# A change to a kernel

A Trainium2 kernel in Tile for eight cores. Each change is traced through the code before it is run; then its result is given, and at the end why.

## The inputs

From the reference program:

~~~python
kernel_name = 'mk_xattn_ffn_d1_seqx_r8_085450'
~~~

The reference program's inputs, by name, type and shape, before any split over the cores:

~~~text
x: bfloat16 [4, 256, 256]
ctx_1024: bfloat16 [4, 256, 128]
L0_xattn_in_proj_w: bfloat16 [256, 128]
L0_xattn_conv_w: bfloat16 [256, 1, 4]
L0_xattn_conv_b: bfloat16 [256]
L0_xattn_x_proj_w: bfloat16 [40, 256]
L0_xattn_dt_proj_w: bfloat16 [256, 8]
L0_xattn_dt_proj_b: bfloat16 [256]
L0_xattn_A_log: bfloat16 [256, 16]
L0_xattn_D: bfloat16 [256]
L0_ffn_router_w: bfloat16 [64, 256]
L0_ffn_w_gate: bfloat16 [64, 128, 256]
L0_ffn_w_up: bfloat16 [64, 128, 256]
L0_ffn_w_down: bfloat16 [64, 256, 128]
~~~

## The kernel

This version passes the check below. Parts that the changes do not touch are left out, as marked.

~~~python
import ml_dtypes
import numpy as np
import concourse.bass as bass
from concourse import mybir
from concourse.masks import make_identity
from concourse.libnrt import PhysicalAddress, get_dma_mask_from_physical, logical_to_physical_core_id
ACT = mybir.ActivationFunctionType
OP = mybir.AluOpType
BF = mybir.dt.bfloat16
F32 = mybir.dt.float32
I32 = mybir.dt.int32
ENG = mybir.EngineType
CAP = 32
def input_shard_spec():
    ab = ("core_a", "core_b")
    return {
        "x": (ab, None, None),
        "ctx_1024": (ab, None, None),
        "L0_xattn_dt_proj_w": ("hbm", None),
        "L0_xattn_dt_proj_b": ("hbm",),
        "L0_xattn_A_log": ("hbm", None),
        "L0_xattn_D": ("hbm",),
    }
def route(arm, rank):
    dst = logical_to_physical_core_id(arm.logical - arm.logical % 8 + rank)
    return PhysicalAddress.from_phys(dst), get_dma_mask_from_physical(int(arm) % 128, dst)
def kernel(tc, ins, outs):
    nc = tc.nc
    V, S, G, T = nc.vector, nc.scalar, nc.gpsimd, nc.tensor
    out = outs[0]
    pid = nc.vector.partition_id()
    half = pid % 2
    other = 1 - half
# ... lines 34 to 41 left out
    c_iot = nc.inline_tensor(bf(np.tile(np.repeat(np.arange(CAP) + 1.0, 8)[None, :], (128, 1))), name="c_iot")
# ... lines 43 to 46 left out
    ) as PS:
        def sb(shape, dt, name):
            return P.tile(shape, dt, name=name)
        def bank(tag, dt=F32, bufs=None):
            return PS.tile([128, 512 if dt == F32 else 1024], dt, name=tag, tag=tag, bufs=bufs)
# ... lines 52 to 55 left out
        xp2 = sb([128, 2, 256], BF, "xp2")
# ... lines 57 to 64 left out
        E = sb([128, 2048], BF, "E")
# ... lines 66 to 72 left out
        ld = nc.sync.dma_start
        ldg = nc.gpsimd.dma_start
        ldg(out=ctx[:], in_=ins["ctx_1024"][0].rearrange("(c p) d -> p c d", p=128))
        make_identity(nc, idb[:])
        idn = idb[:]
        ones = sb([128, 1], BF, "ones")
        G.memset(ones[:], 1.0)
# ... lines 80 to 84 left out
        def warm(n, cols=512):
            dum = PS.tile([128, 512], F32, name="dum", tag="D", bufs=1)
            for _ in range(n):
                T.matmul(dum[:, 0:cols], zero[:, 0:128], zero[:, 0:cols], start=True, stop=True)
        scr = sb([128, 16], BF, "scr")
        V.memset(scr[:, bass.ds(half, 1)], 0.0)
        V.memset(scr[:, bass.ds(other, 1)], 0.0)
        warm(4)
        hT = sb([128, 259], BF, "hT")
        G.memset(hT[:, 0:3], 0.0)
        ldg(out=cbias[:], in_=ins["L0_xattn_conv_b"].rearrange("(c p) -> p c", p=128), allow_slow_non_contiguous=True)
        ldg(out=dtb[:], in_=ins["L0_xattn_dt_proj_b"].rearrange("(p o) -> p o", o=1))
        ldg(out=dsk[:], in_=ins["L0_xattn_D"].rearrange("(p o) -> p o", o=1))
        ld(out=cw[:], in_=ins["L0_xattn_conv_w"].rearrange("(c p) o k -> p c (o k)", p=128))
        ld(out=inw[:], in_=ins["L0_xattn_in_proj_w"].rearrange("(c p) d -> p c d", p=128))
        ld(out=alog[:], in_=ins["L0_xattn_A_log"][:, :])
        ld(out=dtw[:], in_=ins["L0_xattn_dt_proj_w"][:, :])
        ld(out=xp[:], in_=ins["L0_xattn_x_proj_w"][:, :])
        ld(out=rw[:], in_=ins["L0_ffn_router_w"][:, :])
        ld(out=E[:], in_=c_exp[:])
        ld(out=xp2[:], in_=ins["x"][0].rearrange("(s p) d -> p s d", s=2))
        ld(out=cst[:], in_=c_cst[:])
        ld(out=iot_[:], in_=c_iot[:])
        own = bass.ds(nc.sync.partition_id() * 8, 8)
        ld(out=wgn[:], in_=ins["L0_ffn_w_gate"][own].rearrange("e i h -> i e h"))
        ld(out=wun[:], in_=ins["L0_ffn_w_up"][own].rearrange("e i h -> i e h"))
        for c in range(2):
            ld(out=wdn[:, c], in_=ins["L0_ffn_w_down"][own, c * 128 : c * 128 + 128, :].rearrange("e p i -> p e i"))
        yg = [sb([128, 128], BF, f"yg{c}") for c in range(2)]
        yr = sb([128, 128], BF, "yr")
        xnb = sb([128, 256], BF, "xnb")
        xna = sb([128, 8, 256], BF, "xna")
        pcs = [sb([128, 8, 8], BF, f"pcs{c}") for c in range(2)]
        pcr = [sb([128, 8, 8], BF, f"pcr{c}") for c in range(2)]
        part = [[sb([128, 8, 128], BF, "pA")], [sb([128, 8, 64], BF, f"pB{j}") for j in range(2)]]
        rp = [[sb([128, 8, 128], BF, "rA")], [sb([128, 8, 64], BF, f"rB{j}") for j in range(2)]]
        fina = [sb([128, 4, 256], BF, f"fina{th}") for th in range(2)]
        spr = sb([128, 128], BF, "spr")
        spb = sb([128, 128], BF, "spb")
        spa = sb([128, 256], F32, "spa")
        G.memset(spb[:], 0.0)
        eps = sb([128, 1], F32, "eps")
        G.memset(eps[:], 1e-5)
        make_identity(nc, idf[:])
        NDA = 5
        dA = [sb([128, 2, 256], F32, f"dA{k}") for k in range(NDA)]
        for k in range(NDA):
            G.memset(dA[k][:, :, 0:1], 0.0)
        for th in range(2):
            G.memset(fina[th][:], 0.0)
        with tc.collective(
            replica_groups=[list(range(8))],
            shared_outs=[yr[:], xna[:], pcr[0][:], pcr[1][:], *[t[:] for t in rp[0] + rp[1]], spr[:], *[t[:] for t in fina]],
            sems=10,
        ) as cc:
            s_y, s_x, s_p, s_c, s_r0, s_r1, s_r2, s_s, s_f0, s_f1 = cc.sems
            def send(dst, src_of, sem, rank_of):
                for arm in tc.SwitchCoreId([ENG.Pool], n=128):
                    r = arm.logical % 8
                    to = rank_of(r)
                    if to is not None:
                        pa, mask = route(arm, to)
                        cc.remote_dma(dst(r), src_of(r), remote_sem=sem, pid=pa.pnc, routing_id=pa.rid, dma_engine_mask=mask)
            dgD = sb([128, 128], BF, "dgD")
            G.tensor_scalar(out=dgD[:], in0=idn, scalar1=dsk[:], scalar2=None, op0=OP.mult)
            S.preload_act_table_set("natural_log_exp_and_others")
            aneg = sb([128, 16], BF, "aneg")
            aexp = sb([128, 16], F32, "aexp")
            S.activation(aexp[:], alog[:], ACT.Exp)
            S.activation(aneg[:], aexp[:], ACT.Copy, scale=-1.0)
            S.preload_act_table_set("silu_and_others")
            dg = [sb([128, 4, 128], BF, f"dg{c}") for c in range(2)]
            for c in range(2):
                for k in range(4):
                    V.tensor_scalar(out=dg[c][:, k], in0=idn, scalar1=cw[:, c, k : k + 1], scalar2=None, op0=OP.mult)
            wk = sb([128, 2, 4, 128], BF, "wk")
            px = [bank("B"), bank("B")]
            pw = [bank("A"), bank("A")]
            ph = bank("T", BF)
            pt = bank("T", BF)
            dwT = sb([8, 128], BF, "dwT")
            warm(5, 128)
            T.matmul(pw[0][:], inw[:, 0], dg[0][:].rearrange("p k e -> p (k e)"), start=True, stop=True)
            for c in range(2):
                T.transpose(ph[:, c * 128 : c * 128 + 128], ctx[:, c], idn)
            T.matmul(pw[1][:], inw[:, 1], dg[1][:].rearrange("p k e -> p (k e)"), start=True, stop=True)
            T.transpose(pt[0:8, 128:256], dtw[:], idn)
            V.tensor_copy(out=hT[:, 3:259], in_=ph[:, 0:256])
            for k in range(0, 4, 2):
                V.tensor_copy(out=wk[:, 0, k : k + 2].rearrange("p k e -> p (k e)"), in_=pw[0][:, k * 128 : k * 128 + 256])
            S.activation(wk[:, 1].rearrange("p k e -> p (k e)"), pw[1][:], ACT.Copy)
            V.tensor_copy(out=dwT[:], in_=pt[0:8, 128:256])
            EA = sb([128, 2048], BF, "EA")
            def ea(eng, lo, hi):
                eng.tensor_tensor(
                    out=EA[:, lo * 16 : hi * 16].rearrange("p (d n) -> p d n", n=16),
                    in0=E[:, lo * 16 : hi * 16].rearrange("p (d n) -> p d n", n=16),
                    in1=aneg[:].unsqueeze(1).to_broadcast([128, hi - lo, 16]),
                    op=OP.mult,
                )
# ... lines 185 to 228 left out
            BC = sb([128, 2, 256], BF, "BC")
# ... lines 230 to 250 left out
            wdT = sb([128, 8, 256], BF, "wdT")
            def tr_gu(src, dst, kc, es, eng):
                p = bank("T", BF)
                n = len(es)
                for k, e in enumerate(es):
                    T.transpose(p[:, k * 128 : k * 128 + 128], src[:, e, kc * 128 : kc * 128 + 128], idn)
                evict(dst[:, kc, es[0] : es[0] + n].rearrange("p e i -> p (e i)"), p[:, 0 : n * 128], eng)
            def tr_d(q):
                p = bank("T", BF)
                for k in range(4):
                    for hc in range(2):
                        T.transpose(p[:, k * 256 + hc * 128 : k * 256 + hc * 128 + 128], wdn[:, hc, 4 * q + k], idn)
                return wdT[:, 4 * q : 4 * q + 4].rearrange("p e h -> p (e h)"), p[:]
            def evict(dst, src, eng):
                if eng == "S":
                    S.activation(dst, src, ACT.Copy)
                else:
                    V.tensor_copy(out=dst, in_=src)
            NCH = 8
            yps = PS.tile([128, 2, 128], F32, name="yps", tag="Y", bufs=1)
            state = {}
            def front(ch):
# ... lines 273 to 279 left out
                db = W.tile([128, 2, 256], BF, name="db", bufs=5)
# ... lines 281 to 284 left out
                else:
                    dU = W.tile([128, 2, 256], BF, name="dU", bufs=3)
# ... lines 287 to 290 left out
            def scan(ch):
                da, db = state[ch]
                st = W.tile([128, 2, 256], BF, name="st", bufs=5)
                for ks in (slice(0, 1), slice(1, 2)) if ch == 0 else (slice(0, 2),):
                    V.tensor_tensor_scan(
                        out=st[:, ks].rearrange("p k l -> p (k l)"), data0=da[:, ks].rearrange("p k l -> p (k l)"),
                        data1=db[:, ks].rearrange("p k l -> p (k l)"), initial=0.0, op0=OP.mult, op1=OP.add,
                    )
                state[ch] = st
            def back(ch, eng):
                m = W.tile([128, 2, 256], BF, name="m", bufs=4)
                eng.tensor_tensor(out=m[:], in0=state[ch][:], in1=BC[:, 1:2, :].to_broadcast([128, 2, 256]), op=OP.mult)
                state[ch] = m
            def back_mm(ch, last=False):
                m = state[ch]
                for k in range(2):
                    g = 2 * ch + k
                    for h in range(2):
                        T.matmul(
                            yps[:, h, 8 * g : 8 * g + 8], m[:, k, h * 128 : h * 128 + 128], s8,
                            start=False, stop=last and k == 1, skip_group_check=True,
                        )
# ... lines 313 to 358 left out
            back_mm(2)
            warm(1)
            tr_gu(wgn, wgT, 0, hi, "S")
            warm(1)
            scan(6)
            back(4, V)
            back(5, G)
            back_mm(3)
            warm(4)
            tr_gu(wgn, wgT, 1, lo, "S")
            back_mm(4)
            warm(1)
            G.tensor_tensor(out=sz[:], in0=xc[:], in1=gz[:], op=OP.mult)
            scan(7)
            back(6, V)
            prw = bank("A")
            for c in range(2):
                T.transpose(prw[:, c * 64 : c * 64 + 64], rwc[:, c * 128 : c * 128 + 128], idf[0:64, 0:64])
            rwT = sb([128, 2, 64], F32, "rwT")
            S.activation(rwT[:].rearrange("p c e -> p (c e)"), prw[:, 0:128], ACT.Copy)
            back_mm(5)
            psz = bank("A", BF)
            for h in range(2):
                T.transpose(psz[:, h * 128 : h * 128 + 128], sz[:, h * 128 : h * 128 + 128], idn)
            S.activation(szT[:], psz[:, 0:256], ACT.Copy)
            back_mm(6)
            back(7, V)
            back_mm(7, True)
            tr_gu(wgn, wgT, 1, hi, "S")
            tr_gu(wun, wuT, 0, list(range(8)), "S")
            warm(1)
            for c, h in ((1, other), (0, half)):
                V.tensor_tensor(
                    out=yg[c][:], in0=yps[:, bass.ds(h, 1), :].rearrange("p a d -> p (a d)"), in1=szT[:, bass.ds(h * 128, 128)], op=OP.mult
                )
            send(lambda r: yr[:], lambda r: yg[1][:], s_y, lambda r: r ^ 1)
            cc.wait_inc(s_y, 16, acquire=[yr[:]])
            xh = sb([128, 2, 128], F32, "xh")
            pxn = [bank("B"), bank("B")]
            st2 = sb([128, 2, 6], F32, "st2")
            x1T = sb([128, 2, 128], F32, "x1T")
            plg = PS.tile([128, 512], F32, name="plg", tag="Y", bufs=1)
            def resid(c):
                y = yr if c else yg[0]
                V.tensor_tensor(out=xh[:, c], in0=xr[:, bass.ds((other if c else half) * 128, 128)], in1=y[:], op=OP.add)
                T.transpose(pxn[c][:, 0:128], xh[:, c], idf[:])
            resid(0)
            warm(1)
            V.bn_stats(out=st2[:, 0], in_=xh[:, 0])
            resid(1)
            V.tensor_copy(out=x1T[:, 0], in_=pxn[0][:, 0:128])
            T.matmul(plg[:, 0:64], x1T[:, 0], rwT[:, 0], start=True, stop=False)
            V.bn_stats(out=st2[:, 1], in_=xh[:, 1])
            mv2 = sb([128, 2], F32, "mv2")
            rs2 = sb([128, 1], F32, "rs2")
            V.bn_aggr(out=mv2[:], in_=st2[:].rearrange("p c s -> p (c s)"))
            V.tensor_copy(out=x1T[:, 1], in_=pxn[1][:, 0:128])
            S.activation(rs2[:], mv2[:, 1:2], ACT.Ln, bias=eps[:])
            S.activation(rs2[:], rs2[:], ACT.Exp, scale=-0.5)
            T.matmul(plg[:, 0:64], x1T[:, 1], rwT[:, 1], start=False, stop=True)
            lg = plg[:, 0:64]
            tr_gu(wun, wuT, 1, list(range(8)), "S")
            wd0 = tr_d(0)
            V.tensor_scalar(
                out=xnb[:], in0=xh[:].rearrange("p c d -> p (c d)"), scalar1=mv2[:, 0:1], scalar2=rs2[:], op0=OP.subtract, op1=OP.mult
            )
            cc.remote_dma_broadcast_einops(xna[:], xnb[:], remote_sem=s_x, repeat="R t h -> S t R h")
            m8 = sb([128, 8], F32, "m8")
            V.max(out=m8[:], in_=lg)
            rep = sb([128, 64], F32, "rep")
            V.match_replace(out=rep[:], in_to_replace=m8[:], in_values=lg, imm_value=-3.0e38)
            sel = sb([128, 64], BF, "sel")
            V.tensor_tensor(out=sel[:], in0=rep[:], in1=lg, op=OP.not_equal)
            ppos = bank("A")
            T.matmul(ppos[:, 0:64], tri, sel[:], start=True, stop=True)
            T.matmul(ppos[0:1, 64:128], ones[:], sel[:], start=True, stop=True)
            cnt = sb([1, 64], F32, "cnt")
            nmx = sb([128, 1], F32, "nmx")
            V.scalar_tensor_tensor(out=nmx[:], in0=m8[:, 0:1], scalar=-1.0, in1=rs2[:], op0=OP.mult, op1=OP.mult)
            V.scalar_tensor_tensor(
                out=pcs[0][:], in0=ppos[:, 0:64].rearrange("p (s e) -> p s e", e=8), scalar=1.0,
                in1=sel[:].rearrange("p (s e) -> p s e", e=8), op0=OP.add, op1=OP.mult,
            )
            cc.remote_dma_broadcast_einops(pcr[0][:], pcs[0][:], remote_sem=s_p, rearrange="R t S e -> S t R e")
            ex = sb([128, 64], F32, "ex")
            sm = sb([128, 1], F32, "sm")
            S.activation(ex[:], lg, ACT.Exp, bias=nmx[:], scale=rs2[:], accum_out=sm[:])
            S.preload_act_table_set("silu_and_others")
            evict(*wd0, "V")
            S.activation(cnt[:], ppos[0:1, 64:128], ACT.Copy)
            V.reciprocal(out=sm[:], in_=sm[:])
            V.scalar_tensor_tensor(
                out=pcs[1][:], in0=ex[:].rearrange("p (s e) -> p s e", e=8), scalar=sm[:],
                in1=sel[:].rearrange("p (s e) -> p s e", e=8), op0=OP.mult, op1=OP.mult,
            )
            cc.remote_dma_broadcast_einops(pcr[1][:], pcs[1][:], remote_sem=s_c, rearrange="R t S e -> S t R e")
            wd1 = tr_d(1)
            warm(2)
            cc.wait_inc(s_p, 16, acquire=[pcr[0][:]])
            cc.wait_inc(s_x, 16, acquire=[xna[:]])
            cc.wait_inc(s_c, 16, acquire=[pcr[1][:]])
            oh = sb([128, 8, CAP, 8], BF, "oh")
            ohw = sb([128, 8, CAP, 8], BF, "ohw")
            xg = sb([128, 2, 2, 8, 4, CAP], BF, "xg")
            hm = sb([128, 2, 8, 4, CAP], BF, "hm")
            pwT = sb([128, 2, 8, 128], BF, "pwT")
            def onehot(r0, r1):
                rs = slice(r0, r1, 2)
                n = len(range(r0, r1, 2))
                V.tensor_tensor(
                    out=oh[:, rs], in0=iot.unsqueeze(1).to_broadcast([128, n, CAP, 8]),
                    in1=pcr[0][:, rs].unsqueeze(2).to_broadcast([128, n, CAP, 8]), op=OP.is_equal,
                )
            def onehot_w(th):
                rs = slice(th, 8, 2)
                G.tensor_tensor(
                    out=ohw[:, rs], in0=oh[:, rs], in1=pcr[1][:, rs].unsqueeze(2).to_broadcast([128, 4, CAP, 8]), op=OP.mult
                )
            def gather(k, eng):
                r = 2 * (k % 4) + k // 4
                pg = bank("BABATYDB"[k], bufs=1 if k in (5, 6) else None)
                for kc in range(2):
                    T.matmul(
                        pg[:, kc * 256 : kc * 256 + 256], xna[:, r, (kc ^ r % 2) * 128 : (kc ^ r % 2) * 128 + 128], oh[:, r].rearrange("p s e -> p (s e)"),
                        start=True, stop=True,
                    )
                src = pg[:].rearrange("p (k s e) -> p k e s", k=2, e=8)
                dst = xg[:, :, k // 4, :, k % 4, :]
                if eng == "S":
                    S.activation(dst, src, ACT.Copy)
                else:
                    V.tensor_copy(out=dst, in_=src)
            def experts(rh, qs=(0, 1)):
                for q in qs:
                    pg = bank("A")
                    pu = bank("B")
                    for wt, p in ((wgT, pg), (wuT, pu)):
                        for j in range(4):
                            e = 4 * q + j
                            for kc in range(2):
                                T.matmul(
                                    p[:, j * 128 : j * 128 + 128], wt[:, kc, e], xg[:, kc, rh, e].rearrange("p r s -> p (r s)"),
                                    start=kc == 0, stop=kc == 1,
                                )
                    sg = W.tile([128, 512], BF, name="sg", bufs=2)
                    S.activation(sg[:], pg[:], ACT.Silu)
                    V.tensor_tensor(
                        out=hm[:, rh, 4 * q : 4 * q + 4].rearrange("p e r s -> p (e r s)"), in0=sg[:], in1=pu[:], op=OP.mult
                    )
            def scatter_w(rh):
                p = bank("T", BF)
                for q in range(2):
                    for k in range(4):
                        for j in range(4):
                            o = (q * 4 + k) * 128
                            T.transpose(p[32 * j : 32 * j + 32, o : o + 128], ohw[:, 2 * k + rh, :, 4 * q + j], idn, tile_position=(0, 32 * j))
                src = p[:].rearrange("p (q k t) -> p q k t", q=2, k=4)
                if rh:
                    V.tensor_copy(out=pwT[:, :, 4 * rh : 4 * rh + 4], in_=src)
                else:
                    S.activation(pwT[:, :, 4 * rh : 4 * rh + 4], src, ACT.Copy)
            def down(r, tag, eng):
                py = bank(tag, bufs=1 if tag in "YD" else None)
                for q in range(2):
                    for j in range(4):
                        e = 4 * q + j
                        T.matmul(
                            py[32 * j : 32 * j + 32, q * 256 : q * 256 + 256], hm[:, r // 4, e, r % 4, :], wdT[:, e],
                            start=True, stop=True, tile_position=(0, 32 * j),
                        )
                ys = W.tile([128, 512], BF, name="ys", bufs=8)
                if len(eng) == 2:
                    for q in range(2):
                        evict(ys[:, q * 256 : q * 256 + 256], py[:, q * 256 : q * 256 + 256], eng[q])
                else:
                    evict(ys[:], py[:], eng)
                return ys
            def combine(th, o, w, tags, engs):
                for k, (t, eng) in enumerate(zip(tags, engs)):
                    n = 4 // len(tags)
                    pc = bank(t, bufs=1 if t in "YD" else None)
                    for b in range(n):
                        for q in range(2):
                            T.matmul(
                                pc[:, b * 2 * w : b * 2 * w + 2 * w], pwT[:, q, 4 * th + n * k + b],
                                yss[4 * th + n * k + b][:, q * 256 : q * 256 + 256].rearrange("p (c h) -> p c h", c=2)[:, :, o : o + w],
                                start=q == 0, stop=q == 1,
                            )
                    p = part[th][o // 64][:, 2 * n * k : 2 * n * k + 2 * n]
                    evict(p.rearrange("p s h -> p (s h)"), pc[:, 0 : 2 * n * w], eng)
            def exchange(th, j):
                cc.remote_dma_broadcast_einops(
                    rp[th][j][:], part[th][j][:], remote_sem=(s_r0, s_r1, s_r2)[th + j], rearrange="R t S h -> S t R h"
                )
            def total(th, j, tag):
                pf = bank(tag)
                w = 128 if th == 0 else 64
                for r in range(8):
                    T.matmul(pf[:, 0:w], idn, rp[th][j][:, r], start=r == 0, stop=r == 7)
                V.tensor_tensor(out=fina[th][:, 0, j * 64 : j * 64 + w], in0=pf[:, 0:w], in1=xres[:, th, j * 64 : j * 64 + w], op=OP.add)
            def spill(acc):
                key = sb([1, 64], F32, "key")
                eid = sb([1, 64], I32, "eid")
                top = sb([1, 32], F32, "top")
                topi = sb([1, 32], I32, "topi")
                ov = sb([1, 64], F32, "ov")
                nov = sb([1, 1], F32, "nov")
                novi = sb([1, 1], I32, "novi")
                G.iota(eid[:], pattern=[[1, 64]], base=0, channel_multiplier=0)
                V.tensor_copy(out=key[:], in_=eid[:])
                V.scalar_tensor_tensor(out=key[:], in0=cnt[:], scalar=64.0, in1=key[:], op0=OP.mult, op1=OP.add)
                for k in range(4):
                    V.max(out=top[:, 8 * k : 8 * k + 8], in_=key[:])
                    V.match_replace(out=key[:], in_to_replace=top[:, 8 * k : 8 * k + 8], in_values=key[:], imm_value=-1.0)
                V.tensor_copy(out=topi[:], in_=top[:])
                V.tensor_scalar(out=topi[:], in0=topi[:], scalar1=63, scalar2=None, op0=OP.bitwise_and)
                V.tensor_scalar(out=ov[:], in0=cnt[:], scalar1=float(CAP), scalar2=None, op0=OP.is_gt)
                V.tensor_reduce(out=nov[:], in_=ov[:], op=OP.add, axis=mybir.AxisListType.X)
                V.tensor_copy(out=novi[:], in_=nov[:])
                cov = sb([128, 64], F32, "cov")
                V.scalar_tensor_tensor(
                    out=cov[:], in0=pcs[0][:].rearrange("p s e -> p (s e)"), scalar=float(CAP), in1=pcs[1][:].rearrange("p s e -> p (s e)"),
                    op0=OP.is_gt, op1=OP.mult,
                )
                xnn = sb([128, 256], BF, "xnn")
                for c, h in enumerate((half, other)):
                    V.tensor_copy(out=xnn[:, bass.ds(h * 128, 128)], in_=xnb[:, c * 128 : c * 128 + 128])
                xnT = sb([128, 2, 128], BF, "xnT")
                p = bank("T", BF)
                for c in range(2):
                    T.transpose(p[:, c * 128 : c * 128 + 128], xnn[:, c * 128 : c * 128 + 128], idn)
                V.tensor_copy(out=xnT[:].rearrange("p c t -> p (c t)"), in_=p[:, 0:256])
                n = nc.values_load(novi[0:1, 0:1], min_val=1, max_val=31, skip_runtime_bounds_check_because="1024 pairs, over 32 each")
                ws = sb([128, 3, 256], BF, "ws")
                wsT = sb([128, 3, 2, 128], BF, "wsT")
                hs = sb([128, 128], BF, "hs")
                with tc.For_i(0, n, 1) as i:
                    e = nc.values_load(topi[0:1, bass.ds(i, 1)], min_val=0, max_val=63, skip_runtime_bounds_check_because="six bits")
                    ld(out=ws[:, 0], in_=ins["L0_ffn_w_gate"][bass.ds(e, 1)].rearrange("a i h -> i (a h)"))
                    ld(out=ws[:, 1], in_=ins["L0_ffn_w_up"][bass.ds(e, 1)].rearrange("a i h -> i (a h)"))
                    ld(
                        out=ws[:, 2].rearrange("p (c i) -> p c i", c=2),
                        in_=ins["L0_ffn_w_down"][bass.ds(e, 1)].rearrange("a (c p) i -> p (a c) i", p=128),
                    )
                    p = bank("T", BF)
                    for k in range(3):
                        for c in range(2):
                            T.transpose(p[:, (2 * k + c) * 128 : (2 * k + c) * 128 + 128], ws[:, k, c * 128 : c * 128 + 128], idn)
                    S.activation(wsT[:].rearrange("p k c i -> p (k c i)"), p[:, 0:768], ACT.Copy)
                    pg = bank("A")
                    for k in range(2):
                        for c in range(2):
                            T.matmul(pg[:, k * 128 : k * 128 + 128], wsT[:, k, c], xnT[:, c], start=c == 0, stop=c == 1)
                    S.activation(hs[:], pg[:, 0:128], ACT.Silu)
                    V.tensor_tensor(out=hs[:], in0=hs[:], in1=pg[:, 128:256], op=OP.mult)
                    py = bank("B")
                    T.matmul(py[:, 0:256], hs[:], wsT[:, 2].rearrange("p c h -> p (c h)"), start=True, stop=True)
                    V.scalar_tensor_tensor(
                        out=acc[:], in0=py[:, 0:256], scalar=cov[:, bass.ds(e, 1)], in1=acc[:], op0=OP.mult, op1=OP.add
                    )
            onehot(0, 4)
            onehot(4, 8)
            onehot_w(0)
            gather(0, "S")
            gather(1, "S")
            onehot(1, 8)
            onehot_w(1)
            for k in range(2, 8):
                gather(k, "VS"[k % 2])
            evict(*wd1, "V")
            experts(0)
            scatter_w(0)
            experts(1)
            xres = sb([128, 2, 128], F32, "xres")
            for c, h in enumerate((half, other)):
                V.tensor_tensor(
                    out=xres[:, bass.ds(h, 1), :].rearrange("p s d -> p (s d)"),
                    in0=xp2[:, bass.ds(h, 1), bass.ds(half * 128, 128)].rearrange("p s d -> p (s d)"), in1=yg[c][:], op=OP.add,
                )
            mx = sb([1, 8], F32, "mx")
            V.max(out=mx[:], in_=cnt[:])
            most = sb([1, 1], I32, "most")
            V.tensor_copy(out=most[:], in_=mx[:, 0:1])
            yss = [down(0, "Y", "S"), down(1, "D", "V"), down(2, "Y", "S"), down(3, "D", "V")]
            scatter_w(1)
            yss += [down(4, "A", "S"), down(5, "B", "V"), down(6, "A", "S"), down(7, "B", "V")]
            combine(0, 0, 128, "TY", "SV")
            exchange(0, 0)
            combine(1, 0, 64, "TD", "SV")
            exchange(1, 0)
            combine(1, 64, 64, "AB", "SV")
            exchange(1, 1)
            nmost = nc.values_load(most[0:1, 0:1], min_val=0, max_val=128, skip_runtime_bounds_check_because="a count of 128 tokens")
            with tc.If(nmost > CAP):
                V.memset(spa[:], 0.0)
                spill(spa)
                own, far = (spa[:, bass.ds(h * 128, 128)] for h in (half, other))
                xo = xres[:, bass.ds(half, 1), :].rearrange("p s d -> p (s d)")
                V.tensor_tensor(out=xo, in0=xo, in1=own, op=OP.add)
                V.tensor_copy(out=spb[:], in_=far)
            send(lambda r: spr[:], lambda r: spb[:], s_s, lambda r: r ^ 1)
            cc.wait_inc(s_s, 16, acquire=[spr[:]])
            for s_r, t in ((s_r0, rp[0][0]), (s_r1, rp[1][0]), (s_r2, rp[1][1])):
                cc.wait_inc(s_r, 16, acquire=[t[:]])
            warm(2)
            xo = xres[:, bass.ds(other, 1), :].rearrange("p s d -> p (s d)")
            V.tensor_tensor(out=xo, in0=xo, in1=spr[:], op=OP.add)
            total(0, 0, "A")
            total(1, 0, "B")
            total(1, 1, "A")
            pieces = ((0, 0, 128, s_f0), (1, 0, 64, s_f1), (1, 64, 64, s_f1))
            for arm in tc.SwitchCoreId([ENG.Pool], n=128):
                r = arm.logical % 8
                if r:
                    pa, mask = route(arm, 0)
                    for th, o, w, sem in pieces:
                        cc.remote_dma(
                            fina[th][:, r // 2, r % 2 * 128 + o : r % 2 * 128 + o + w], fina[th][:, 0, o : o + w],
                            remote_sem=sem, pid=pa.pnc, routing_id=pa.rid, dma_engine_mask=mask,
                        )
            rows = out[:, :, :].rearrange("b (s p) f -> p s b f", s=2)
            for th, sem in ((0, s_f0), (1, s_f1)):
                for arm in tc.SwitchCoreId([ENG.Pool], n=128):
                    if arm.logical % 8 == 0:
                        me = int(arm) % 128
                        n = 0
                        for r in range(1, 8):
                            src = logical_to_physical_core_id(arm.logical + r)
                            n += (1 + th) * get_dma_mask_from_physical(src, me).bit_count()
                        cc.wait_inc(sem, n, acquire=[fina[th][:]])
                nc.sync.dma_start(out=rows[:, th], in_=fina[th][:])
~~~

## The check

Each version is built for the chip and then run in the instruction-level simulator with its race detector on. The run must end, and the outputs must be finite and agree with the reference within bounds. A version can fail by a data race, a semaphore race, a deadlock, NaN or inf, wrong values, a read of memory that it has not written, or a refusal by the build. The simulator fills memory that was never written with NaN and refuses most reads of bytes that still belong to an earlier tile. Tile gives a tile its slot at its first write; tiles of one tag take their slots in the order in which the code first writes them, while other ready work may be reordered; a deadlock over slots is found when the kernel is built. The race detector takes semaphore waits and drains, with what follows from them, as order. Queue order serves between TensorE's matmuls and transposes, except in the row-tile case below; on another engine it does not order a compute instruction's write after an earlier compute instruction's read, whatever the distance. It also counts as data races, when nothing orders them, two engines on one PSUM bank and 32-partition quadrant, reads included; two matmuls from different row tiles of one tiling mode into one bank and quadrant; and two Pool instructions in which different Q7 cores both read or both write the same 16 partitions, the cores being counted from each operand's start partition. A wait on an engine's compute instruction covers its earlier compute instructions. Most reads of SBUF or PSUM bytes last written under another tensor's name are refused, padding included.

## Change 1, to the kernel above

~~~diff
--- before.py
+++ after.py
@@ -123,6 +123,7 @@
         spb = sb([128, 128], BF, "spb")
         spa = sb([128, 256], F32, "spa")
         G.memset(spb[:], 0.0)
+        G.memset(spa[:], 0.0)
         eps = sb([128, 1], F32, "eps")
         G.memset(eps[:], 1e-5)
         make_identity(nc, idf[:])
@@ -405,6 +406,12 @@
             resid(0)
             warm(1)
             V.bn_stats(out=st2[:, 0], in_=xh[:, 0])
+            xres = sb([128, 2, 128], F32, "xres")
+            for c, h in enumerate((half, other)):
+                V.tensor_tensor(
+                    out=xres[:, bass.ds(h, 1), :].rearrange("p s d -> p (s d)"),
+                    in0=xp2[:, bass.ds(h, 1), bass.ds(half * 128, 128)].rearrange("p s d -> p (s d)"), in1=yg[c][:], op=OP.add,
+                )
             resid(1)
             V.tensor_copy(out=x1T[:, 0], in_=pxn[0][:, 0:128])
             T.matmul(plg[:, 0:64], x1T[:, 0], rwT[:, 0], start=True, stop=False)
@@ -432,7 +439,6 @@
             ppos = bank("A")
             T.matmul(ppos[:, 0:64], tri, sel[:], start=True, stop=True)
             T.matmul(ppos[0:1, 64:128], ones[:], sel[:], start=True, stop=True)
-            cnt = sb([1, 64], F32, "cnt")
             nmx = sb([128, 1], F32, "nmx")
             V.scalar_tensor_tensor(out=nmx[:], in0=m8[:, 0:1], scalar=-1.0, in1=rs2[:], op0=OP.mult, op1=OP.mult)
             V.scalar_tensor_tensor(
@@ -444,8 +450,11 @@
             sm = sb([128, 1], F32, "sm")
             S.activation(ex[:], lg, ACT.Exp, bias=nmx[:], scale=rs2[:], accum_out=sm[:])
             S.preload_act_table_set("silu_and_others")
+            mx = sb([1, 8], F32, "mx")
+            V.max(out=mx[:], in_=ppos[0:1, 64:128])
+            most = sb([1, 1], I32, "most")
+            V.tensor_copy(out=most[:], in_=mx[:, 0:1])
             evict(*wd0, "V")
-            S.activation(cnt[:], ppos[0:1, 64:128], ACT.Copy)
             V.reciprocal(out=sm[:], in_=sm[:])
             V.scalar_tensor_tensor(
                 out=pcs[1][:], in0=ex[:].rearrange("p (s e) -> p s e", e=8), scalar=sm[:],
@@ -454,6 +463,72 @@
             cc.remote_dma_broadcast_einops(pcr[1][:], pcs[1][:], remote_sem=s_c, rearrange="R t S e -> S t R e")
             wd1 = tr_d(1)
             warm(2)
+            def spill(acc):
+                cnt = sb([1, 64], F32, "cnt")
+                V.tensor_copy(out=cnt[:], in_=ppos[0:1, 64:128])
+                key = sb([1, 64], F32, "key")
+                eid = sb([1, 64], I32, "eid")
+                top = sb([1, 32], F32, "top")
+                topi = sb([1, 32], I32, "topi")
+                ov = sb([1, 64], F32, "ov")
+                nov = sb([1, 1], F32, "nov")
+                novi = sb([1, 1], I32, "novi")
+                G.iota(eid[:], pattern=[[1, 64]], base=0, channel_multiplier=0)
+                V.tensor_copy(out=key[:], in_=eid[:])
+                V.scalar_tensor_tensor(out=key[:], in0=cnt[:], scalar=64.0, in1=key[:], op0=OP.mult, op1=OP.add)
+                for k in range(4):
+                    V.max(out=top[:, 8 * k : 8 * k + 8], in_=key[:])
+                    V.match_replace(out=key[:], in_to_replace=top[:, 8 * k : 8 * k + 8], in_values=key[:], imm_value=-1.0)
+                V.tensor_copy(out=topi[:], in_=top[:])
+                V.tensor_scalar(out=topi[:], in0=topi[:], scalar1=63, scalar2=None, op0=OP.bitwise_and)
+                V.tensor_scalar(out=ov[:], in0=cnt[:], scalar1=float(CAP), scalar2=None, op0=OP.is_gt)
+                V.tensor_reduce(out=nov[:], in_=ov[:], op=OP.add, axis=mybir.AxisListType.X)
+                V.tensor_copy(out=novi[:], in_=nov[:])
+                cov = sb([128, 64], F32, "cov")
+                V.scalar_tensor_tensor(
+                    out=cov[:], in0=pcs[0][:].rearrange("p s e -> p (s e)"), scalar=float(CAP), in1=pcs[1][:].rearrange("p s e -> p (s e)"),
+                    op0=OP.is_gt, op1=OP.mult,
+                )
+                xnn = sb([128, 256], BF, "xnn")
+                for c, h in enumerate((half, other)):
+                    V.tensor_copy(out=xnn[:, bass.ds(h * 128, 128)], in_=xnb[:, c * 128 : c * 128 + 128])
+                xnT = sb([128, 2, 128], BF, "xnT")
+                p = bank("T", BF)
+                for c in range(2):
+                    T.transpose(p[:, c * 128 : c * 128 + 128], xnn[:, c * 128 : c * 128 + 128], idn)
+                V.tensor_copy(out=xnT[:].rearrange("p c t -> p (c t)"), in_=p[:, 0:256])
+                n = nc.values_load(novi[0:1, 0:1], min_val=1, max_val=31, skip_runtime_bounds_check_because="1024 pairs, over 32 each")
+                ws = sb([128, 3, 256], BF, "ws")
+                wsT = sb([128, 3, 2, 128], BF, "wsT")
+                hs = sb([128, 128], BF, "hs")
+                with tc.For_i(0, n, 1) as i:
+                    e = nc.values_load(topi[0:1, bass.ds(i, 1)], min_val=0, max_val=63, skip_runtime_bounds_check_because="six bits")
+                    ld(out=ws[:, 0], in_=ins["L0_ffn_w_gate"][bass.ds(e, 1)].rearrange("a i h -> i (a h)"))
+                    ld(out=ws[:, 1], in_=ins["L0_ffn_w_up"][bass.ds(e, 1)].rearrange("a i h -> i (a h)"))
+                    ld(
+                        out=ws[:, 2].rearrange("p (c i) -> p c i", c=2),
+                        in_=ins["L0_ffn_w_down"][bass.ds(e, 1)].rearrange("a (c p) i -> p (a c) i", p=128),
+                    )
+                    p = bank("T", BF)
+                    for k in range(3):
+                        for c in range(2):
+                            T.transpose(p[:, (2 * k + c) * 128 : (2 * k + c) * 128 + 128], ws[:, k, c * 128 : c * 128 + 128], idn)
+                    S.activation(wsT[:].rearrange("p k c i -> p (k c i)"), p[:, 0:768], ACT.Copy)
+                    pg = bank("A")
+                    for k in range(2):
+                        for c in range(2):
+                            T.matmul(pg[:, k * 128 : k * 128 + 128], wsT[:, k, c], xnT[:, c], start=c == 0, stop=c == 1)
+                    S.activation(hs[:], pg[:, 0:128], ACT.Silu)
+                    V.tensor_tensor(out=hs[:], in0=hs[:], in1=pg[:, 128:256], op=OP.mult)
+                    py = bank("B")
+                    T.matmul(py[:, 0:256], hs[:], wsT[:, 2].rearrange("p c h -> p (c h)"), start=True, stop=True)
+                    V.scalar_tensor_tensor(
+                        out=acc[:], in0=py[:, 0:256], scalar=cov[:, bass.ds(e, 1)], in1=acc[:], op0=OP.mult, op1=OP.add
+                    )
+            nmost = nc.values_load(most[0:1, 0:1], min_val=0, max_val=128, skip_runtime_bounds_check_because="a count of 128 tokens")
+            with tc.If(nmost > CAP):
+                spill(spa)
+                V.tensor_copy(out=spb[:], in_=spa[:, bass.ds(other * 128, 128)])
             cc.wait_inc(s_p, 16, acquire=[pcr[0][:]])
             cc.wait_inc(s_x, 16, acquire=[xna[:]])
             cc.wait_inc(s_c, 16, acquire=[pcr[1][:]])
@@ -556,66 +631,16 @@
                 for r in range(8):
                     T.matmul(pf[:, 0:w], idn, rp[th][j][:, r], start=r == 0, stop=r == 7)
                 V.tensor_tensor(out=fina[th][:, 0, j * 64 : j * 64 + w], in0=pf[:, 0:w], in1=xres[:, th, j * 64 : j * 64 + w], op=OP.add)
-            def spill(acc):
-                key = sb([1, 64], F32, "key")
-                eid = sb([1, 64], I32, "eid")
-                top = sb([1, 32], F32, "top")
-                topi = sb([1, 32], I32, "topi")
-                ov = sb([1, 64], F32, "ov")
-                nov = sb([1, 1], F32, "nov")
-                novi = sb([1, 1], I32, "novi")
-                G.iota(eid[:], pattern=[[1, 64]], base=0, channel_multiplier=0)
-                V.tensor_copy(out=key[:], in_=eid[:])
-                V.scalar_tensor_tensor(out=key[:], in0=cnt[:], scalar=64.0, in1=key[:], op0=OP.mult, op1=OP.add)
-                for k in range(4):
-                    V.max(out=top[:, 8 * k : 8 * k + 8], in_=key[:])
-                    V.match_replace(out=key[:], in_to_replace=top[:, 8 * k : 8 * k + 8], in_values=key[:], imm_value=-1.0)
-                V.tensor_copy(out=topi[:], in_=top[:])
-                V.tensor_scalar(out=topi[:], in0=topi[:], scalar1=63, scalar2=None, op0=OP.bitwise_and)
-                V.tensor_scalar(out=ov[:], in0=cnt[:], scalar1=float(CAP), scalar2=None, op0=OP.is_gt)
-                V.tensor_reduce(out=nov[:], in_=ov[:], op=OP.add, axis=mybir.AxisListType.X)
-                V.tensor_copy(out=novi[:], in_=nov[:])
-                cov = sb([128, 64], F32, "cov")
-                V.scalar_tensor_tensor(
-                    out=cov[:], in0=pcs[0][:].rearrange("p s e -> p (s e)"), scalar=float(CAP), in1=pcs[1][:].rearrange("p s e -> p (s e)"),
-                    op0=OP.is_gt, op1=OP.mult,
-                )
-                xnn = sb([128, 256], BF, "xnn")
-                for c, h in enumerate((half, other)):
-                    V.tensor_copy(out=xnn[:, bass.ds(h * 128, 128)], in_=xnb[:, c * 128 : c * 128 + 128])
-                xnT = sb([128, 2, 128], BF, "xnT")
-                p = bank("T", BF)
-                for c in range(2):
-                    T.transpose(p[:, c * 128 : c * 128 + 128], xnn[:, c * 128 : c * 128 + 128], idn)
-                V.tensor_copy(out=xnT[:].rearrange("p c t -> p (c t)"), in_=p[:, 0:256])
-                n = nc.values_load(novi[0:1, 0:1], min_val=1, max_val=31, skip_runtime_bounds_check_because="1024 pairs, over 32 each")
-                ws = sb([128, 3, 256], BF, "ws")
-                wsT = sb([128, 3, 2, 128], BF, "wsT")
-                hs = sb([128, 128], BF, "hs")
-                with tc.For_i(0, n, 1) as i:
-                    e = nc.values_load(topi[0:1, bass.ds(i, 1)], min_val=0, max_val=63, skip_runtime_bounds_check_because="six bits")
-                    ld(out=ws[:, 0], in_=ins["L0_ffn_w_gate"][bass.ds(e, 1)].rearrange("a i h -> i (a h)"))
-                    ld(out=ws[:, 1], in_=ins["L0_ffn_w_up"][bass.ds(e, 1)].rearrange("a i h -> i (a h)"))
-                    ld(
-                        out=ws[:, 2].rearrange("p (c i) -> p c i", c=2),
-                        in_=ins["L0_ffn_w_down"][bass.ds(e, 1)].rearrange("a (c p) i -> p (a c) i", p=128),
-                    )
-                    p = bank("T", BF)
-                    for k in range(3):
-                        for c in range(2):
-                            T.transpose(p[:, (2 * k + c) * 128 : (2 * k + c) * 128 + 128], ws[:, k, c * 128 : c * 128 + 128], idn)
-                    S.activation(wsT[:].rearrange("p k c i -> p (k c i)"), p[:, 0:768], ACT.Copy)
-                    pg = bank("A")
-                    for k in range(2):
-                        for c in range(2):
-                            T.matmul(pg[:, k * 128 : k * 128 + 128], wsT[:, k, c], xnT[:, c], start=c == 0, stop=c == 1)
-                    S.activation(hs[:], pg[:, 0:128], ACT.Silu)
-                    V.tensor_tensor(out=hs[:], in0=hs[:], in1=pg[:, 128:256], op=OP.mult)
-                    py = bank("B")
-                    T.matmul(py[:, 0:256], hs[:], wsT[:, 2].rearrange("p c h -> p (c h)"), start=True, stop=True)
-                    V.scalar_tensor_tensor(
-                        out=acc[:], in0=py[:, 0:256], scalar=cov[:, bass.ds(e, 1)], in1=acc[:], op0=OP.mult, op1=OP.add
-                    )
+            def give(pieces):
+                for arm in tc.SwitchCoreId([ENG.Pool], n=128):
+                    r = arm.logical % 8
+                    if r:
+                        pa, mask = route(arm, 0)
+                        for th, o, w, sem in pieces:
+                            cc.remote_dma(
+                                fina[th][:, r // 2, r % 2 * 128 + o : r % 2 * 128 + o + w], fina[th][:, 0, o : o + w],
+                                remote_sem=sem, pid=pa.pnc, routing_id=pa.rid, dma_engine_mask=mask,
+                            )
             onehot(0, 4)
             onehot(4, 8)
             onehot_w(0)
@@ -626,56 +651,32 @@
             for k in range(2, 8):
                 gather(k, "VS"[k % 2])
             evict(*wd1, "V")
+            send(lambda r: spr[:], lambda r: spb[:], s_s, lambda r: r ^ 1)
+            cc.wait_inc(s_s, 16, acquire=[spr[:]])
             experts(0)
             scatter_w(0)
-            experts(1)
-            xres = sb([128, 2, 128], F32, "xres")
-            for c, h in enumerate((half, other)):
-                V.tensor_tensor(
-                    out=xres[:, bass.ds(h, 1), :].rearrange("p s d -> p (s d)"),
-                    in0=xp2[:, bass.ds(h, 1), bass.ds(half * 128, 128)].rearrange("p s d -> p (s d)"), in1=yg[c][:], op=OP.add,
-                )
-            mx = sb([1, 8], F32, "mx")
-            V.max(out=mx[:], in_=cnt[:])
-            most = sb([1, 1], I32, "most")
-            V.tensor_copy(out=most[:], in_=mx[:, 0:1])
-            yss = [down(0, "Y", "S"), down(1, "D", "V"), down(2, "Y", "S"), down(3, "D", "V")]
-            scatter_w(1)
-            yss += [down(4, "A", "S"), down(5, "B", "V"), down(6, "A", "S"), down(7, "B", "V")]
+            experts(1, (0,))
+            for h, sp in ((half, spa[:, bass.ds(half * 128, 128)]), (other, spr[:])):
+                xo = xres[:, bass.ds(h, 1), :].rearrange("p s d -> p (s d)")
+                V.tensor_tensor(out=xo, in0=xo, in1=sp, op=OP.add)
+            yss = [down(0, "Y", "S"), down(1, "D", "V"), down(2, "A", "S"), down(3, "B", "V")]
+            experts(1, (1,))
             combine(0, 0, 128, "TY", "SV")
             exchange(0, 0)
+            scatter_w(1)
+            yss += [down(4, "D", "S"), down(5, "A", "V"), down(6, "B", "S"), down(7, "Y", "V")]
             combine(1, 0, 64, "TD", "SV")
             exchange(1, 0)
             combine(1, 64, 64, "AB", "SV")
             exchange(1, 1)
-            nmost = nc.values_load(most[0:1, 0:1], min_val=0, max_val=128, skip_runtime_bounds_check_because="a count of 128 tokens")
-            with tc.If(nmost > CAP):
-                V.memset(spa[:], 0.0)
-                spill(spa)
-                own, far = (spa[:, bass.ds(h * 128, 128)] for h in (half, other))
-                xo = xres[:, bass.ds(half, 1), :].rearrange("p s d -> p (s d)")
-                V.tensor_tensor(out=xo, in0=xo, in1=own, op=OP.add)
-                V.tensor_copy(out=spb[:], in_=far)
-            send(lambda r: spr[:], lambda r: spb[:], s_s, lambda r: r ^ 1)
-            cc.wait_inc(s_s, 16, acquire=[spr[:]])
-            for s_r, t in ((s_r0, rp[0][0]), (s_r1, rp[1][0]), (s_r2, rp[1][1])):
-                cc.wait_inc(s_r, 16, acquire=[t[:]])
-            warm(2)
-            xo = xres[:, bass.ds(other, 1), :].rearrange("p s d -> p (s d)")
-            V.tensor_tensor(out=xo, in0=xo, in1=spr[:], op=OP.add)
+            cc.wait_inc(s_r0, 16, acquire=[rp[0][0][:]])
             total(0, 0, "A")
+            give(((0, 0, 128, s_f0),))
+            cc.wait_inc(s_r1, 16, acquire=[rp[1][0][:]])
+            cc.wait_inc(s_r2, 16, acquire=[rp[1][1][:]])
             total(1, 0, "B")
             total(1, 1, "A")
-            pieces = ((0, 0, 128, s_f0), (1, 0, 64, s_f1), (1, 64, 64, s_f1))
-            for arm in tc.SwitchCoreId([ENG.Pool], n=128):
-                r = arm.logical % 8
-                if r:
-                    pa, mask = route(arm, 0)
-                    for th, o, w, sem in pieces:
-                        cc.remote_dma(
-                            fina[th][:, r // 2, r % 2 * 128 + o : r % 2 * 128 + o + w], fina[th][:, 0, o : o + w],
-                            remote_sem=sem, pid=pa.pnc, routing_id=pa.rid, dma_engine_mask=mask,
-                        )
+            give(((1, 0, 64, s_f1), (1, 64, 64, s_f1)))
             rows = out[:, :, :].rearrange("b (s p) f -> p s b f", s=2)
             for th, sem in ((0, s_f0), (1, s_f1)):
                 for arm in tc.SwitchCoreId([ENG.Pool], n=128):
~~~

### Trace

1. Hunks in order.
 a. `G.memset(spa[:], 0.0)` at the start: `spa`, 128 x 256 F32.
 b. `xres` and its two V adds move before `resid(1)`; they touch `xp2`, `yg[0]`, `yg[1]`.
 c. `cnt` and its S copy leave; `V.max` now reads `ppos[0:1, 64:128]` in PSUM into `mx`, then `most`.
 d. `spill` moves up, gains a `cnt` copy from `ppos`, and its `tc.If` now stands after `wd1 = tr_d(1)` and `warm(2)`, before the waits on `s_p`, `s_x`, `s_c`. Tags A, B, T.
 e. `give(pieces)` wraps the Pool switch of final sends.
 f. Send and wait on `s_s` move after `evict(*wd1, "V")`; `experts(1)` is split; tags of `down` change; `scatter_w(1)` moves after `exchange(0, 0)`.
 The old If, spill add and `warm(2)` leave; `give` is called twice, the first time between the waits on `s_r0` and `s_r1`.

2. Who writes `spa` before its unconditional read `spa[:, bass.ds(half * 128, 128)]`? The Pool memset covers all 256 columns. When the If is not taken the add contributes zero; when taken, `acc[:] = py * cov + acc` starts from zero. The removed `V.memset(spa[:], 0.0)` is thus replaced. `spb` keeps its own memset, and the If overwrites it with `spa[:, bass.ds(other * 128, 128)]`. Both are defined on both paths.

3. Does `xres` read anything early? `yg[c]` is written for c=1 and c=0 just before the `yr` send; `xp2` is loaded near the start. The column choice is `half * 128` and row group `h`, as in the removed block. All SBUF operands start at partition 0, so the quadrant hazard on VectorE is absent. The send of `yg[1]` only reads, so sharing is harmless.

4. Are the counts read legally? `V.max(out=mx[:], in_=ppos[0:1, 64:128])` has one PSUM input, and the Trainium skill's page on PSUM permits VectorE one such tensor input, F32 here. The bytes come from `T.matmul(ppos[0:1, 64:128], ones[:], sel[:], ...)`, start and stop both set. The earlier matmul in the bank is complete in itself, so cleared bits cost nothing. `cnt` is now written by V inside `spill` before `key` and `ov` read it. No reader of `cnt` is left outside: `mx` was the other, and it reads `ppos`.

5. Is `ppos` still its bank's owner when the If reads it? After it, tags used are T by `tr_d(1)`, D by `warm(2)`. In `spill`, the first A tile is `pg`, written after the `cnt` copy. Tag A showed two simultaneously open tiles in `pw = [bank("A"), bank("A")]`, so at least two slots. Even if `pg` took the `ppos` slot, the `cnt` copy is before it. Outside, `gather(1)` is the next A in code order. Closed by code order plus the dependency of a slot's release on every accessor, the If's included.

6. Can T run out in the If? Order of T tiles: `wd0`, `wd1`, spill's `p`, loop `p`. `evict(*wd0, "V")` precedes `wd1`; `evict(*wd1, "V")` comes after the If, so `wd1` holds one slot throughout. Two T tiles are open in `ph`, `pt`, so two slots exist. Spill's `p` takes the slot of `wd0`; `V.tensor_copy(out=xnT...)` is its last reader. The loop's first trip needs a slot: that of spill's `p`, already read. A middle and the last trip reuse it after the S copy into `wsT`. A strict rotation would ask for the slot of `wd1`, whose eviction is outside; slots come from a free pool instead, so the free one serves. The suspicion closes on that rule.

7. Other tags in the loop: `pg` in A is read by `hs` operations, `py` in B by the final V operation. B's earlier `pxn` tiles were read by `x1T` copies. Nothing unevicted holds A or B.

8. Could the early If deadlock across cores? Its body has local loads and compute only. Before it every core has traced its three broadcasts; the waits on `s_x`, `s_p`, `s_c` come after. A core with no overflow merely waits longer. The loop's back-edge resets its own semaphores; `s_*` belong to the collective. In-flight broadcasts read `xnb` and `pcs`, which `spill` only reads.

9. `s_s`: one send from `r ^ 1`, one wait of 16, `spr` in `shared_outs`. The send's source `spb` is final after the If. On each core the send precedes its wait and needs nothing from the peer's later work, so no cycle. `spr` is acquired before `V.tensor_tensor(out=xo, in0=xo, in1=sp)`.

10. Are the spill halves right? `half` gets local `spa`, `other` gets `spr`, which the peer filled from its `other`, equal to this core's `half` columns. That is the pairing of the removed code. Both adds precede `total`, the first reader of the sums.

11. `down` reorder. `down(0..3)` read `hm[:, 0]`, written by `experts(0)`. `experts(1, (0,))` fills `hm[:, 1, 0:4]`, `experts(1, (1,))` fills 4 to 7, and only then do `down(4..7)` read `hm[:, 1]`. `yss[0..3]` exist for `combine(0, ...)`, with `pwT` 0 to 3 from `scatter_w(0)`; `scatter_w(1)` fills 4 to 7 before `combine(1, ...)`. `ys` has eight slots for eight tiles.

12. Banks after the retagging: Y is `down(0)`, combine, `down(7)`; D is `down(1)`, `down(4)`, combine. Each is evicted within its own call, `bufs=1` for both, so no tile waits behind an unevicted one. `down(2, "A")` and `down(3, "B")` pass `bufs=None`, as other A and B banks. T: combine, `scatter_w(1)`, combine, each evicted. The column tiles `(0, 32 * j)` share one row tile, so the row-tile conflict does not arise.

13. `give`: first call sends one piece on `s_f0`; second sends two on `s_f1`. Core 0 waits for `(1 + th)` times the mask bits of seven sources: 1 and 2, matching. The first send reads `fina[0][:, 0, 0:128]`, written by `total(0, 0, "A")`, whose data `s_r0` acquires. At core 0 arrivals start at column 128 of block 0, disjoint from its own total.

14. Space: `cnt`, `mx`, `most`, `xres` keep their sizes; no growth. Part of `front` is left out, but no moved line depends on it.

15. The riskiest new access is the T allocation in `spill` with `wd1` unevicted, next to the read of `ppos` inside the If. The first closes because `evict(*wd0, "V")` frees a slot and `xnT`'s copy frees it again; the second because every later A tile follows the `cnt` copy. No fault stands, so the forecast is a pass, with some doubt over PSUM tiles living across the If.

Verdict before the run: it passes the check (chance of passing: 77 in 100).

### Result

The version deadlocked.

~~~text
concourse.bass_interp.DeadlockException: Deadlock detected!
Tile T_810 (needed by I-778, BassTileConditionalBlock from kernel.py::529) is waiting for a slot of tag 'T' (without tag= or offset=, a tile's tag is its name) of pool 'ps' (bufs=2); only 1 of that tag's slots is held (by T_759), but this control-flow block can't start until as many are free as its body uses.
If the tiles on a line above must be live at the same time, raise bufs= for their tag or give some of them another tag.
Core 0, ins I-865, InstRemoteWaitInc from kernel.py::532 deadlocked waiting for instruction I-778, BassTileConditionalBlock from kernel.py::529 to start in instruction I-865
Core 0, ins I-866, InstRemoteWaitInc from kernel.py::533 deadlocked waiting for instruction I-865, InstRemoteWaitInc from kernel.py::532 to start in instruction I-866
Core 0, ins I-867, InstRemoteWaitInc from kernel.py::534 deadlocked waiting for instruction I-866, InstRemoteWaitInc from kernel.py::533 to start in instruction I-867
Core 0, ins I-873, InstTensorTensor from kernel.py::543 deadlocked waiting for instruction I-865, InstRemoteWaitInc from kernel.py::532 to complete in instruction I-873
Core 0, ins I-873, InstTensorTensor from kernel.py::543 deadlocked waiting for instruction I-778, BassTileConditionalBlock from kernel.py::529 to start in instruction I-873
Core 0, ins I-874, InstTensorTensor from kernel.py::543 deadlocked waiting for instruction I-865, InstRemoteWaitInc from kernel.py::532 to complete in instruction I-874
Core 0, ins I-874, InstTensorTensor from kernel.py::543 deadlocked waiting for instruction I-873, InstTensorTensor from kernel.py::543 to start in instruction I-874
Core 0, ins I-875, InstTensorTensor from kernel.py::549 deadlocked waiting for instruction I-873, InstTensorTensor from kernel.py::543 to complete in instruction I-875
[cut]
~~~

## Trying a fix

The message says tile T_810 of tag `T` (bufs=2), needed by the conditional block I-778, waits while T_759 holds one slot; the block cannot start until as many slots are free as its body uses. The body has two `T` tiles: `p` for `xnT` and `p` in the loop. `wd0` is evicted earlier, so T_759 is `wd1`: its only reader, `evict(*wd1, "V")`, stands after the block. Two are needed, one is free. Change 1 set this off by moving the `tc.If` in front of that eviction. The other printed lines follow from the block; the message is cut. One repair is to free `wd1` first. Moving its eviction there needs no ninth bank and keeps the early spill. In `A`, `ppos` leaves one slot for `pg`; `B` holds nothing.

~~~diff
--- before.py
+++ after.py
@@ -463,4 +463,5 @@
             cc.remote_dma_broadcast_einops(pcr[1][:], pcs[1][:], remote_sem=s_c, rearrange="R t S e -> S t R e")
             wd1 = tr_d(1)
+            evict(*wd1, "V")
             warm(2)
             def spill(acc):
@@ -651,5 +652,4 @@
             for k in range(2, 8):
                 gather(k, "VS"[k % 2])
-            evict(*wd1, "V")
             send(lambda r: spr[:], lambda r: spb[:], s_s, lambda r: r ^ 1)
             cc.wait_inc(s_s, 16, acquire=[spr[:]])
~~~

With `wd0` and `wd1` both evicted before the block, both `T` slots can be free and its two tiles fit. The eviction needs only the transposes of `wdn`, and `wdT` is read first in `down`, so its data is unchanged. The remaining risk is `ppos`, live across the block in tag `A`: one slot must serve `pg`, which it should. A race hidden behind the deadlock, around the early `give` or the spill exchange, is possible but not seen. Chance of passing: 83 in 100.

The patched version passed the check.

The run confirms that with `wd1` evicted before the block the build completes and the check passes; the patched version was not run on a chip. The patch cures the fault for the check and keeps the early spill. It gives up the copy's later place, after the gathers. Moving `wd1 = tr_d(1)` behind the block is another place to mend, untested. "needs no ninth bank" and the one slot left in `A` rest on the pool's bufs, whose line is left out: the message prints bufs=2 for tag `T`, and the `A` and `B` tiles likewise pass no bufs of their own, so two slots each are inferred.

## Why change 1 failed

The deciding rule is the message's: a control-flow block starts only when as many slots of a tag are free as its whole body uses beyond those that its tiles already hold. Slots that its tiles could hand on to each other inside do not count. Before the change the If stood after `evict(*wd1, "V")` and the combines, with every `T` tile evicted in code order ahead of it, so both slots could be free at its start.

On a chip. The build stops while the instructions are being ordered, so no program exists and nothing reaches a chip.

The trace in hindsight. Step 6 went wrong. It noticed that "`wd1` holds one slot throughout" and listed both spill tiles, then had the loop's `p` reuse the slot of spill's `p`, closing with "slots come from a free pool instead, so the free one serves". That assumes it is enough that slots are handed out one by one inside the body, while an If is scheduled as a discrete unit and can't start until as many are free as its body uses. The printed order, `wd1 = tr_d(1)`, the If, `evict(*wd1, "V")`, shows the shortage before any run.

Step 15 repeats the false closure. Step 5 lets `pg` take the slot of `ppos`, by the same wrong picture; the need in A is met instead by its other slot, since `pg` is the only A tile that the body uses besides `ppos`, which already holds its own. Step 7 says "Nothing unevicted holds A or B", which is false at the block's start: `ppos` still holds an A slot there, since the `cnt` copy inside the If is its last reader. Step 8 is about waits between cores and the loop's semaphores, and it does not bear on the result.

To carry over. When a control-flow block comes to stand where a pool tile is open whose last reader comes inside or after the block, count the slots of each tag that the whole body uses, nested loop included, one for each tile up to the tag's bufs. Compare that with the slots left free at the block's start together with those that its own tiles already hold, not with those that its tiles could reuse in turn.
